# Peeled first batch with a shared wait helper that drops non-positive counts, and a reordered VectorE step in a raw Bass graph-attention kernel

A Trainium2 kernel in raw Bass, reviewed for correctness before it was run.

## The reference

~~~python
import numpy as np
import jax
import jax.numpy as jnp
def _softmax(x, axis=-1):
    return jax.nn.softmax(x, axis=axis)
def _gelu(x):
    return jax.nn.gelu(x, approximate=True)
def _silu(x):
    return jax.nn.silu(x)
def _sigmoid(x):
    return jax.nn.sigmoid(x)
def _layernorm(x, axis=-1, eps=1e-05):
    m = jnp.mean(x, axis=axis, keepdims=True)
    v = jnp.var(x, axis=axis, keepdims=True)
    return (x - m) / jnp.sqrt(v + eps)
def _scatter_add(tgt, idx, src, axis=0):
    return tgt.at[idx].add(src)
def _segment_sum(src, seg, n):
    return jax.ops.segment_sum(src, seg, n)
kernel_name = 'mk_adj_preln_d1_adj_r2_7eca2c'
def setup_inputs(seed: int=0):
    np.random.seed(seed)
    _w = jnp.asarray
    def _rec_inputs():
        import jax
        import jax.numpy as jnp
        _gk = jax.random.key(seed)
        x = -0.0002928 + 1 * jax.random.normal(jax.random.fold_in(_gk, 1), (8, 1024, 256), jnp.float32)
        _a = jax.random.bernoulli(jax.random.fold_in(_gk, 2), 0.00390625, (1024, 1024))
        _af = _a.astype(jnp.float32)
        adj = _af
        return (x, adj)
    x, adj = _rec_inputs()
    def _L0_gnn_setup():
        import jax, jax.numpy as jnp
        import numpy as np
        B, N, D, H = (4, 1024, 256, 8)
        HD = D // H
        key = jax.random.key(seed)
        ks = jax.random.split(key, 10)
        x = jax.random.normal(ks[0], (B, N, D), dtype=jnp.float32)
        adj = (jax.random.uniform(ks[1], (N, N)) < 0.1).astype(jnp.float32)
        s = 1.0 / np.sqrt(D)
        Wq = jax.random.normal(ks[2], (D, D), dtype=jnp.float32) * s
        Wk = jax.random.normal(ks[3], (D, D), dtype=jnp.float32) * s
        Wv = jax.random.normal(ks[4], (D, D), dtype=jnp.float32) * s
        Wo = jax.random.normal(ks[5], (D, D), dtype=jnp.float32) * s
        bq = jnp.zeros((D,), jnp.float32)
        bk = jnp.zeros((D,), jnp.float32)
        bv = jnp.zeros((D,), jnp.float32)
        bo = jnp.zeros((D,), jnp.float32)
        return {'x': x, 'adj': adj, 'Wq': Wq, 'bq': bq, 'Wk': Wk, 'bk': bk, 'Wv': Wv, 'bv': bv, 'Wo': Wo, 'bo': bo}
    _L0_gnn_all = _L0_gnn_setup()
    _L0_gnn_in = {k: v for k, v in _L0_gnn_all.items() if k in ('Wq', 'bq', 'Wk', 'bk', 'Wv', 'bv', 'Wo', 'bo')}
    del _L0_gnn_all
    return {'x': x, 'adj': adj, 'L0_gnn_Wq': _L0_gnn_in['Wq'], 'L0_gnn_bq': _L0_gnn_in['bq'], 'L0_gnn_Wk': _L0_gnn_in['Wk'], 'L0_gnn_bk': _L0_gnn_in['bk'], 'L0_gnn_Wv': _L0_gnn_in['Wv'], 'L0_gnn_bv': _L0_gnn_in['bv'], 'L0_gnn_Wo': _L0_gnn_in['Wo'], 'L0_gnn_bo': _L0_gnn_in['bo']}
def reference(x, adj, L0_gnn_Wq, L0_gnn_bq, L0_gnn_Wk, L0_gnn_bk, L0_gnn_Wv, L0_gnn_bv, L0_gnn_Wo, L0_gnn_bo):
    import jax
    import jax.numpy as jnp
    def _L0_gnn_ref(x, adj, Wq, bq, Wk, bk, Wv, bv, Wo, bo):
        import jax, jax.numpy as jnp
        import numpy as np
        B, N, D, H = (4, 1024, 256, 8)
        HD = D // H
        b, n, d = x.shape
        q = (x @ Wq + bq).reshape(b, n, H, HD)
        k = (x @ Wk + bk).reshape(b, n, H, HD)
        v = (x @ Wv + bv).reshape(b, n, H, HD)
        scores = jnp.einsum('bqhd,bkhd->bhqk', q, k) / jnp.sqrt(jnp.float32(HD))
        scores = scores + (1.0 - adj)[None, None, :, :] * -1000000000.0
        attn = jax.nn.softmax(scores, axis=-1)
        out = jnp.einsum('bhqk,bkhd->bqhd', attn, v).reshape(b, n, d)
        return out @ Wo + bo
    h = jnp.maximum(_layernorm(x, axis=-1), 0.0)
    x = x + _L0_gnn_ref(h, adj, L0_gnn_Wq, L0_gnn_bq, L0_gnn_Wk, L0_gnn_bk, L0_gnn_Wv, L0_gnn_bv, L0_gnn_Wo, L0_gnn_bo)
    return x
_drawn_inputs = setup_inputs
def setup_inputs(seed=0):
    import zlib
    import numpy as np
    out = dict(_drawn_inputs(seed))
    spreads = {'L0_gnn_bq': (0.0, 0.664),
     'L0_gnn_bk': (0.0, 0.8),
     'L0_gnn_bv': (0.0, 0.1),
     'L0_gnn_bo': (0.0, 0.1)}
    factors = {}
    for name, (base, spread) in spreads.items():
        noise = np.random.default_rng([zlib.crc32(name.encode()), seed]).standard_normal(out[name].shape)
        drawn = base * np.exp(spread * noise) if base else spread * noise
        out[name] = jnp.asarray(drawn.astype(out[name].dtype))
    for name, factor in factors.items():
        out[name] = (out[name] * factor).astype(out[name].dtype)
    return out
~~~

## The kernel before

This version passed the check below.

~~~python
from contextlib import ExitStack
import concourse.bass as bass
from concourse import mybir
F32 = mybir.dt.float32
F32R = mybir.dt.float32r
ALU = mybir.AluOpType
ACT = mybir.ActivationFunctionType
P = 128
DMA = 16
def graph_attention(nc, x, adj, Wq, bq, Wk, bk, Wv, bv, Wo, bo, out):
    B, N, D = x.shape
    HD = 32
    HG = P // HD
    G = D // P
    TILES = N // P
    QH = 512
    HALVES = N // QH
    QT = QH // P
    CHUNKS = G * HALVES
    CU = HG * QT
    U = CHUNKS * CU
    QUARTERS = N // 256
    AHEAD = 3
    RING = AHEAD + 1
    SCALE = -float(HD) ** -0.5
    REP = 4 * HG * DMA
    PREP = [("q", 1, 0, 0), ("k", (1, 0), 4, 0), ("v", (1, 0), 5, 0), ("v", (1, 1), 6, 0), ("k", (1, 1), 8, 0),
            ("q", 2, 14, 0), ("q", 3, 30, 0),
            ("h", 0, 32, 1), ("h", 1, 33, 1), ("h", 2, 40, 1), ("h", 3, 41, 1),
            ("k", (0, 0), 42, 1), ("v", (0, 0), 43, 1), ("v", (0, 1), 44, 1), ("k", (0, 1), 46, 1),
            ("o", (0, 0), 49, 0), ("o", (0, 1), 50, 0), ("q", 0, 52, 1),
            ("o", (1, 0), U, 0), ("o", (1, 1), U, 0)]
    FIRST = [("h", 0), ("h", 1), ("h", 2), ("h", 3), ("k", (0, 0)), ("k", (0, 1)),
             ("v", (0, 0)), ("v", (0, 1)), ("q", 0)]
    STATS_AT = {18: 0, 20: 1, 35: 2, 37: 3}
    NTH = {"h": {q: q + 1 for q in range(QUARTERS)},
           "qk": {("k", (0, 0)): 1, ("k", (0, 1)): 2, ("q", 0): 3, ("q", 1): 4, ("k", (1, 0)): 5, ("k", (1, 1)): 6,
                  ("q", 2): 7, ("q", 3): 8},
           "v": {(0, 0): 1, (0, 1): 2, (1, 0): 3, (1, 1): 4},
           "o": {(0, 0): 1, (0, 1): 2, (1, 0): 3, (1, 1): 4}}
    OPERANDS_FOR_CHUNK = [3, 4, 7, 8]
    def nth(b, what, arg):
        if what in "qk":
            return 8 * b + NTH["qk"][(what, arg)]
        return 4 * b + NTH[what][arg]
    def prep_at(s, last):
        return [(w, a, n) for w, a, at, n in PREP if at == s and not (last and n)]
    def wait_apart(eng, semaphore, value):
        eng.wait_ge(semaphore, value)
        eng.sem_inc(wait_passed, 1)
    with ExitStack() as ctx:
        def sb(name, shape, dt=F32):
            return ctx.enter_context(nc.sbuf_tensor(name, shape, dt))
        def ps(name, shape):
            return ctx.enter_context(nc.psum_tensor(name, shape, F32))
        def sem(name):
            return ctx.enter_context(nc.semaphore(name))
        mask = sb("mask", [P, TILES, N])
        k4 = [sb(f"k4_{g}", [P, HG, N], F32R) for g in range(G)]
        q4 = [sb(f"q4_{i}", [P, HG, QH], F32R) for i in range(2)]
        split_hi = sb("split_hi", [P, QH], F32R)
        split_lo = sb("split_lo", [P, QH], F32R)
        v_sb = [sb(f"v_{g}", [P, TILES, P]) for g in range(G)]
        ring = sb("ring", [P, RING, N])
        probs_t = sb("probs_t", [P, HG, TILES, QH])
        xh = sb("xh", [P, 2, 2, D])
        h_t = sb("h_t", [P, G, N])
        attn_t = sb("attn_t", [P, HALVES + 1, QH])
        res = sb("res", [P, 2, 2, D])
        wq_sb, wk_sb, wv_sb, wo_sb = (sb(n, [P, G, D]) for n in ("wq_sb", "wk_sb", "wv_sb", "wo_sb"))
        bq_sb, bk_sb = sb("bq_sb", [P, G]), sb("bk_sb", [P, G])
        bv_sb, bo_sb = sb("bv_sb", [P, D]), sb("bo_sb", [P, D])
        ident = sb("ident", [P, P])
        rowmin, rowsum, rowinv = (sb(n, [P, RING]) for n in ("rowmin", "rowsum", "rowinv"))
        stats = sb("stats", [P, 2, 6])
        moments = sb("moments", [P, 2, 2])
        var_eps, rstd, minus_half = (sb(n, [P, 2]) for n in ("var_eps", "rstd", "minus_half"))
        scores = [ps(f"scores_{i}", [P, N]) for i in range(2)]
        block_t = [ps(f"block_t_{i}", [P, QT * P]) for i in range(2)]
        attn = ps("attn", [P, QH])
        prep = ps("prep", [P, QH])
        adj_loaded = [sem(f"adj_loaded_{i}") for i in range(TILES)]
        wk_loaded, wq_loaded, wv_loaded, wo_loaded = (sem(f"w{n}_loaded") for n in "kqvo")
        biases_loaded = sem("biases_loaded")
        x_loaded = [sem(f"x_loaded_{i}") for i in range(2)]
        res_loaded = [sem(f"res_loaded_{i}") for i in range(2)]
        y_stored = [sem(f"y_stored_{i}") for i in range(2)]
        ident_zeroed, ident_ready = sem("ident_zeroed"), sem("ident_ready")
        half_ready, mask_ready, wq_scaled = sem("half_ready"), sem("mask_ready"), sem("wq_scaled")
        bn_done, aggr_done, var_ready, rstd_ready = (sem(n) for n in ("bn_done", "aggr_done", "var_ready", "rstd_ready"))
        xn_ready = sem("xn_ready")
        product = {"h": sem("h_product"), "qk": sem("qk_product"), "v": sem("v_product"), "o": sem("o_product")}
        h_ready, hi_ready, split_ready, v_ready, y_ready = (
            sem(n) for n in ("h_ready", "hi_ready", "split_ready", "v_ready", "y_ready"))
        spread_done = sem("spread_done")
        res_biased = sem("res_biased")
        scores_ready = sem("scores_ready")
        masked_ready = sem("masked_ready")
        exp_ready = sem("exp_ready")
        inv_ready = sem("inv_ready")
        probs_ready = sem("probs_ready")
        block_ready = [sem(f"block_ready_{i}") for i in range(2)]
        block_taken = [sem(f"block_taken_{i}") for i in range(2)]
        half_used = [sem(f"half_used_{i}") for i in range(2)]
        attn_taken = sem("attn_taken")
        wait_passed = sem("wait_passed")
        def unit(u):
            return u // (HALVES * CU), u // CU % HALVES, u // QT % HG, u % QT
        def quarter_view(t, b, q):
            return t[b, q * 256:(q + 1) * 256, :].rearrange("(t p) d -> p t d", p=P)
        block = ctx.enter_context(nc.Block())
        @block.sync
        def _(sp):
            def spread(b, what, arg, first=False):
                wait_apart(sp, split_ready, nth(b, what, arg))
                if not first:
                    back = CU * (arg - 1) if what == "q" else HALVES * CU * (arg[0] - 1)
                    wait_apart(sp, scores_ready, U * b + back)
                for j in range(HG):
                    for r in range(4):
                        if what == "k":
                            part = (split_hi, split_hi, split_lo, split_lo)[r]
                            dst = k4[arg[0]][r * HD:(r + 1) * HD, j, arg[1] * QH:(arg[1] + 1) * QH]
                        else:
                            part = (split_hi, split_lo)[r % 2]
                            dst = q4[arg % 2][r * HD:(r + 1) * HD, j, :]
                        sp.dma_start(dst.bitcast(F32), part[j * HD:(j + 1) * HD, :].bitcast(F32)).then_inc(spread_done, DMA)
            def load_x(b, q):
                sp.dma_start(xh[:, q % 2, :, :], quarter_view(x, b, q)).then_inc(x_loaded[q % 2], DMA)
            def load_res(b, half):
                for p in range(2):
                    wait_apart(sp, y_stored[p], DMA * (2 * b + half))
                    sp.dma_start(res[:, p, :, :], quarter_view(x, b, 2 * half + p)).then_inc(res_loaded[p], DMA)
            def store_y(b, half):
                for p in range(2):
                    wait_apart(sp, y_ready, nth(b, "o", (half, p)))
                    sp.dma_start(quarter_view(out, b, 2 * half + p), res[:, p, :, :]).then_inc(y_stored[p], DMA)
            load_x(0, 0)
            load_x(0, 1)
            for v, t in ((bq, bq_sb), (bk, bk_sb)):
                sp.dma_start(t[:, :], v.rearrange("(g p) -> p g", p=P),
                             allow_slow_non_contiguous=True).then_inc(biases_loaded, DMA)
            for v, t in ((bv, bv_sb), (bo, bo_sb)):
                sp.dma_start(t[:, :], v.partition_broadcast(P)).then_inc(biases_loaded, DMA)
            for q in (2, 3):
                wait_apart(sp, product["h"], nth(0, "h", q - 2))
                load_x(0, q)
            for what, arg in FIRST:
                if what in "qk":
                    spread(0, what, arg, first=True)
            def batch(b, last):
                spread(b, "q", 1)
                spread(b, "k", (1, 0))
                spread(b, "k", (1, 1))
                if not last:
                    wait_apart(sp, product["h"], nth(b, "h", QUARTERS - 1))
                    load_x(b + 1, 0)
                    load_x(b + 1, 1)
                spread(b, "q", 2)
                load_res(b, 0)
                spread(b, "q", 3)
                if not last:
                    for q in (2, 3):
                        wait_apart(sp, product["h"], nth(b + 1, "h", q - 2))
                        load_x(b + 1, q)
                    spread(b + 1, "k", (0, 0))
                    spread(b + 1, "k", (0, 1))
                store_y(b, 0)
                load_res(b, 1)
                if not last:
                    spread(b + 1, "q", 0)
                store_y(b, 1)
            with sp.Fori(0, B - 1) as b:
                batch(b, False)
            batch(B - 1, True)
            for p in range(2):
                sp.wait_ge(y_stored[p], DMA * 2 * B)
        @block.tensor
        def _(pe):
            def prep_product(b, what, arg):
                if what == "h":
                    pe.wait_ge(xn_ready, nth(b, "h", arg))
                    for c in range(G):
                        for t in range(2):
                            mm = pe.transpose(prep[:, (2 * c + t) * P:(2 * c + t + 1) * P],
                                              xh[:, arg % 2, t, c * P:(c + 1) * P], ident[:, :])
                    mm.then_inc(product["h"], 1)
                elif what in "qk":
                    g, half = divmod(arg, HALVES) if what == "q" else arg
                    w = wq_sb if what == "q" else wk_sb
                    for c in range(G):
                        mm = pe.matmul(prep[:, :], w[:, c, g * P:(g + 1) * P], h_t[:, c, half * QH:(half + 1) * QH],
                                       start=(c == 0), stop=(c == G - 1))
                    mm.then_inc(product["qk"], 1)
                elif what == "v":
                    g, half = arg
                    for t in range(QT):
                        at = half * QH + t * P
                        for c in range(G):
                            mm = pe.matmul(prep[:, t * P:(t + 1) * P], h_t[:, c, at:at + P],
                                           wv_sb[:, c, g * P:(g + 1) * P], start=(c == 0), stop=(c == G - 1))
                    mm.then_inc(product["v"], 1)
                else:
                    half, pair = arg
                    pe.wait_ge(attn_taken, CHUNKS * b + HALVES + half + 1)
                    for t in range(2):
                        at = (2 * pair + t) * P
                        for g in range(G):
                            mm = pe.matmul(prep[:, t * D:(t + 1) * D], attn_t[:, half if g == 0 else HALVES, at:at + P],
                                           wo_sb[:, g, :], start=(g == 0), stop=(g == G - 1))
                    mm.then_inc(product["o"], 1)
            def prep_bank_free(b, what, arg):
                free = {"h": h_ready, "q": split_ready, "k": split_ready, "v": v_ready, "o": y_ready}[what]
                pe.wait_ge(free, nth(b, what, arg))
            def score(b, u, first=False):
                g, half, j, qt = unit(u)
                if u % CU == 0:
                    pe.wait_ge(spread_done, REP * (8 * b + OPERANDS_FOR_CHUNK[u // CU]))
                if not (first and u < 2):
                    pe.wait_ge(masked_ready, U * b + u - 1)
                for n in range(N // QH):
                    mm = pe.matmul(scores[u % 2][:, n * QH:(n + 1) * QH], q4[half][:, j, qt * P:(qt + 1) * P],
                                   k4[g][:, j, n * QH:(n + 1) * QH], start=True, stop=True)
                mm.then_inc(scores_ready, 1)
            def transposes(b, u):
                pe.wait_ge(probs_ready, U * b + u + 1)
                for i in range(2):
                    pe.wait_ge(block_taken[i], U * b + u)
                    for t in range(QT):
                        at = (i * QT + t) * P
                        mm = pe.transpose(block_t[i][:, t * P:(t + 1) * P], ring[:, u % RING, at:at + P], ident[:, :])
                    mm.then_inc(block_ready[i], 1)
            def attend(b, c):
                for i in range(2):
                    pe.wait_ge(block_taken[i], U * b + CU * (c + 1))
                pe.wait_ge(v_ready, nth(b, "v", (c // HALVES, 1)))
                pe.wait_ge(attn_taken, CHUNKS * b + c)
                for kt in range(TILES):
                    for j in range(HG):
                        mm = pe.matmul(attn[j * HD:(j + 1) * HD, :], v_sb[c // HALVES][:, kt, j * HD:(j + 1) * HD],
                                       probs_t[:, j, kt, :], start=(kt == 0), stop=(kt == TILES - 1))
                    if kt % QT == QT - 1:
                        mm.then_inc(half_used[kt // QT], 1)
            pe.wait_ge(ident_ready, 1)
            for n, (what, arg) in enumerate(FIRST):
                if n > 0:
                    prep_bank_free(0, *FIRST[n - 1])
                if (what, arg) == ("k", (0, 0)):
                    pe.wait_ge(wk_loaded, DMA)
                if (what, arg) == ("v", (0, 0)):
                    pe.wait_ge(wv_loaded, DMA)
                if (what, arg) == ("q", 0):
                    pe.wait_ge(wq_scaled, 1)
                prep_product(0, what, arg)
            pe.wait_ge(wo_loaded, DMA)
            for u in range(AHEAD):
                score(0, u, first=True)
            def batch(b, last):
                before = None
                for s in range(U):
                    if s + AHEAD < U:
                        score(b, s + AHEAD)
                    elif s < U - 1 and not last:
                        score(b + 1, s + AHEAD - U)
                    for what, arg, n in prep_at(s, last):
                        if before is None:
                            prep_bank_free(b, "q", 0)
                            pe.wait_ge(y_ready, 4 * b)
                        else:
                            prep_bank_free(*before)
                        before = (b + n, what, arg)
                        prep_product(*before)
                    if s % CU == 0 and s > 0:
                        attend(b, s // CU - 1)
                    transposes(b, s)
                if not last:
                    score(b + 1, AHEAD - 1)
                attend(b, CHUNKS - 1)
                for what, arg, n in prep_at(U, last):
                    prep_bank_free(*before)
                    before = (b, what, arg)
                    prep_product(*before)
            with pe.Fori(0, B - 1) as b:
                batch(b, False)
            batch(B - 1, True)
        @block.vector
        def _(dve):
            def moments_of(b, q):
                dve.wait_ge(x_loaded[q % 2], DMA * (2 * b + q // 2 + 1))
                for t in range(2):
                    bn = dve.bn_stats(stats[:, t, :], xh[:, q % 2, t, :])
                bn.then_inc(bn_done, 1)
                wait_apart(dve, bn_done, nth(b, "h", q))
                for t in range(2):
                    aggr = dve.bn_aggr(moments[:, t, :], stats[:, t, :])
                aggr.then_inc(aggr_done, 1)
                dve.wait_ge(aggr_done, nth(b, "h", q))
                dve.tensor_scalar(var_eps[:, :], moments[:, :, 1], 1e-5, None, ALU.add).then_inc(var_ready, 1)
            def normalise_x(b, q):
                dve.wait_ge(rstd_ready, nth(b, "h", q))
                for t in range(2):
                    ts = dve.tensor_scalar(xh[:, q % 2, t, :], xh[:, q % 2, t, :], moments[:, t, 0:1], rstd[:, t:t + 1],
                                           ALU.subtract, ALU.mult)
                ts.then_inc(xn_ready, 1)
            def prep_out(b, what, arg, first=False):
                if what in "qk":
                    g = arg // HALVES if what == "q" else arg[0]
                    dve.wait_ge(hi_ready, nth(b, what, arg))
                    dve.scalar_tensor_tensor(out=split_lo[:, :], in0=prep[:, :],
                                             scalar=(bq_sb if what == "q" else bk_sb)[:, g:g + 1],
                                             in1=split_hi[:, :].bitcast(F32),
                                             op0=ALU.add, op1=ALU.subtract).then_inc(split_ready, 1)
                elif what == "v":
                    g, half = arg
                    dve.wait_ge(product["v"], nth(b, what, arg))
                    if not first:
                        dve.wait_ge(half_used[1], CHUNKS * b + HALVES * (g - 1))
                    bias = bv_sb[:, g * P:(g + 1) * P].unsqueeze(1).broadcast_to([P, QT, P])
                    dve.tensor_tensor(v_sb[g][:, half * QT:(half + 1) * QT, :],
                                      prep[:, :].rearrange("p (t n) -> p t n", n=P), bias, ALU.add).then_inc(v_ready, 1)
                elif what == "o":
                    half, pair = arg
                    dve.wait_ge(product["o"], nth(b, what, arg))
                    dve.wait_ge(res_biased, nth(b, what, arg))
                    dve.tensor_tensor(res[:, pair, :, :], prep[:, :].rearrange("p (t n) -> p t n", n=D),
                                      res[:, pair, :, :], ALU.add).then_inc(y_ready, 1)
            def mask_and_min(b, u, first=False):
                g, half, j, qt = unit(u)
                dve.wait_ge(mask_ready, half * QT + qt + 1)
                if not first:
                    dve.wait_ge(block_ready[1], U * b + u + 1 - RING)
                wait_apart(dve, scores_ready, U * b + u + 1)
                slot = u % RING
                dve.tensor_tensor_reduce(ring[:, slot, :], scores[u % 2][:, :], mask[:, half * QT + qt, :], 1.0, 3.4e38,
                                         ALU.add, ALU.min, rowmin[:, slot:slot + 1]).then_inc(masked_ready, 1)
            def invert_sum(b, u):
                dve.wait_ge(exp_ready, U * b + u + 1)
                slot = u % RING
                dve.reciprocal(rowinv[:, slot:slot + 1], rowsum[:, slot:slot + 1]).then_inc(inv_ready, 1)
            def take_block(b, u):
                g, half, j, qt = unit(u)
                dve.wait_ge(block_ready[0], U * b + u + 1)
                if u % CU == 0:
                    dve.wait_ge(half_used[0], CHUNKS * b + u // CU)
                dve.tensor_copy(probs_t[:, j, 0:QT, qt * P:(qt + 1) * P],
                                block_t[0][:, :].rearrange("p (t n) -> p t n", n=P)).then_inc(block_taken[0], 1)
            for q in range(QUARTERS):
                moments_of(0, q)
                normalise_x(0, q)
            dve.wait_ge(wq_loaded, DMA)
            dve.wait_ge(biases_loaded, 4 * DMA)
            dve.tensor_scalar(bq_sb[:, :], bq_sb[:, :], SCALE, None, ALU.mult)
            dve.tensor_scalar(wq_sb[:, :, :], wq_sb[:, :, :], SCALE, None, ALU.mult).then_inc(wq_scaled, 1)
            dve.wait_ge(wq_scaled, 1)
            for what, arg in FIRST:
                prep_out(0, what, arg, first=True)
            for u in range(AHEAD):
                mask_and_min(0, u, first=True)
            for u in range(AHEAD - 1):
                invert_sum(0, u)
            def batch(b, last):
                for s in range(U):
                    if s == U - 1:
                        take_block(b, s)
                    for at, todo in ((s + AHEAD, mask_and_min), (s + AHEAD - 1, invert_sum)):
                        if at < U:
                            todo(b, at)
                        elif not last:
                            todo(b + 1, at - U)
                    if s < U - 1:
                        take_block(b, s)
                    for what, arg, n in prep_at(s, last):
                        prep_out(b + n, what, arg)
                    if not last:
                        if s in STATS_AT:
                            moments_of(b + 1, STATS_AT[s])
                        if s - 1 in STATS_AT:
                            normalise_x(b + 1, STATS_AT[s - 1])
                for what, arg, n in prep_at(U, last):
                    prep_out(b, what, arg)
            with dve.Fori(0, B - 1) as b:
                batch(b, False)
            batch(B - 1, True)
        @block.scalar
        def _(act):
            def prep_out(b, what, arg, first=False):
                if what == "h":
                    act.wait_ge(product["h"], nth(b, what, arg))
                    act.activation(h_t[:, :, arg * 256:(arg + 1) * 256], prep[:, :].rearrange("p (c n) -> p c n", c=G),
                                   ACT.Relu).then_inc(h_ready, 1)
                elif what in "qk":
                    g = arg // HALVES if what == "q" else arg[0]
                    act.wait_ge(product["qk"], nth(b, what, arg))
                    if not (first and nth(0, what, arg) == 1):
                        act.wait_ge(spread_done, REP * (nth(b, what, arg) - 1))
                    act.activation(split_hi[:, :], prep[:, :], ACT.Identity,
                                   bias=(bq_sb if what == "q" else bk_sb)[:, g:g + 1]).then_inc(hi_ready, 1)
            def exponential(b, u):
                act.wait_ge(masked_ready, U * b + u + 1)
                slot = u % RING
                act.activation(ring[:, slot, :], ring[:, slot, :], ACT.Exp, bias=rowmin[:, slot:slot + 1], scale=-1.0,
                               accum_out=rowsum[:, slot:slot + 1]).then_inc(exp_ready, 1)
            def take_block(b, u):
                g, half, j, qt = unit(u)
                act.wait_ge(block_ready[1], U * b + u + 1)
                if u % CU == 0:
                    act.wait_ge(half_used[1], CHUNKS * b + u // CU)
                act.copy(probs_t[:, j, QT:TILES, qt * P:(qt + 1) * P],
                         block_t[1][:, :].rearrange("p (t n) -> p t n", n=P)).then_inc(block_taken[1], 1)
            def take_attn(b, c):
                act.wait_ge(half_used[1], CHUNKS * b + c + 1)
                act.copy(attn_t[:, min(c, HALVES), :], attn[:, :]).then_inc(attn_taken, 1)
            for i in range(TILES):
                act.dma_start(mask[:, i, :], adj[i * P:(i + 1) * P, :]).then_inc(adj_loaded[i], DMA)
            for n, (what, arg) in enumerate(FIRST):
                if n == QUARTERS:
                    act.wait_ge(biases_loaded, 4 * DMA)
                    act.wait_ge(wq_scaled, 1)
                prep_out(0, what, arg, first=True)
            for u in range(AHEAD):
                exponential(0, u)
            def batch(b, last):
                for s in range(U):
                    busy = s % CU == 0 or prep_at(s, last)
                    if not busy:
                        take_block(b, s)
                    if s + AHEAD < U:
                        exponential(b, s + AHEAD)
                    elif not last:
                        exponential(b + 1, s + AHEAD - U)
                    for what, arg, n in prep_at(s, last):
                        prep_out(b + n, what, arg)
                    if s % CU == 0 and s > 0:
                        take_attn(b, s // CU - 1)
                    if busy:
                        take_block(b, s)
                take_attn(b, CHUNKS - 1)
            with act.Fori(0, B - 1) as b:
                batch(b, False)
            batch(B - 1, True)
        @block.gpsimd
        def _(pool):
            def root(b, q):
                pool.wait_ge(var_ready, nth(b, "h", q))
                pool.tensor_tensor(rstd[:, :], var_eps[:, :], minus_half[:, :], ALU.pow).then_inc(rstd_ready, 1)
            def divide(b, u):
                wait_apart(pool, inv_ready, U * b + u + 1)
                slot = u % RING
                pool.tensor_scalar(ring[:, slot, :], ring[:, slot, :], rowinv[:, slot:slot + 1], 1.0,
                                   ALU.mult, ALU.mult).then_inc(probs_ready, 1)
            def bias_res(b, half):
                for p in range(2):
                    pool.wait_ge(res_loaded[p], DMA * (2 * b + half + 1))
                    bias = bo_sb[:, :].unsqueeze(1).broadcast_to([P, 2, D])
                    pool.tensor_tensor(res[:, p, :, :], res[:, p, :, :], bias, ALU.add).then_inc(res_biased, 1)
            for w, t, loaded in ((Wk, wk_sb, wk_loaded), (Wq, wq_sb, wq_loaded), (Wv, wv_sb, wv_loaded),
                                 (Wo, wo_sb, wo_loaded)):
                pool.dma_start(t[:, :, :], w.rearrange("(c p) n -> p c n", p=P)).then_inc(loaded, DMA)
            pool.memset(minus_half[:, :], -0.5).then_inc(half_ready, 1)
            pool.memset(ident[:, :], 0.0).then_inc(ident_zeroed, 1)
            pool.wait_ge(ident_zeroed, 1)
            pool.affine_select(out=ident[:, :], in_=ident[:, :], compare_op=ALU.not_equal, fill=1.0, base=0,
                               pattern=[[-1, P]], channel_multiplier=1).then_inc(ident_ready, 1)
            pool.wait_ge(half_ready, 1)
            for q in range(QUARTERS):
                root(0, q)
            for i in range(TILES):
                pool.wait_ge(adj_loaded[i], DMA)
                pool.tensor_scalar(mask[:, i, :], mask[:, i, :], -1.0, -1e9, ALU.add, ALU.mult).then_inc(mask_ready, 1)
            pool.wait_ge(biases_loaded, 4 * DMA)
            def batch(b, last):
                for u in range(U):
                    divide(b, u)
                    at = u - AHEAD + 1
                    if at in STATS_AT and not last:
                        root(b + 1, STATS_AT[at])
                    if u in (3 * CU - 6, U - 6):
                        bias_res(b, u // (3 * CU))
            with pool.Fori(0, B - 1) as b:
                batch(b, False)
            batch(B - 1, True)
_INS = ["x", "adj", "L0_gnn_Wq", "L0_gnn_bq", "L0_gnn_Wk", "L0_gnn_bk", "L0_gnn_Wv", "L0_gnn_bv", "L0_gnn_Wo", "L0_gnn_bo"]
def kernel(**inputs):
    import numpy as _np
    import concourse.bacc as _bacc
    from concourse import mybir as _mybir
    from concourse.bass_utils import run_bass_kernel_spmd as _run
    nc = _bacc.Bacc("TRN2", target_bir_lowering=False, num_devices=1)
    arrays, args = {}, []
    for name in _INS:
        a = _np.ascontiguousarray(inputs[name])
        arrays[f"in_{name}_dram"] = a
        args.append(nc.dram_tensor(f"in_{name}_dram", a.shape, _mybir.dt.from_np(a.dtype), kind="ExternalInput").ap())
    shape = arrays["in_x_dram"].shape
    args.append(nc.dram_tensor("out_0_dram", shape, _mybir.dt.float32, kind="ExternalOutput").ap())
    graph_attention(nc, *args)
    r = _run(nc, [arrays], core_ids=[0])
    return r.results[0]["out_0_dram"]
~~~

## The change

The change removes the `first` flags and `wait_apart` and routes the batch-dependent waits through one helper, `wait_for`, which emits nothing when the count is a Python integer of zero or less. Batch 0 is unrolled ahead of each engine's loop, so its trivially true waits vanish at build time and the loop covers batches 1 to B-2. In each VectorE step, the PSUM block is now taken before the reciprocal of a later row sum, so that TensorE gets its block bank back sooner.

~~~diff
--- before.py
+++ after.py
@@ -44,11 +44,14 @@
             return 8 * b + NTH["qk"][(what, arg)]
         return 4 * b + NTH[what][arg]
     def prep_at(s, last):
         return [(w, a, n) for w, a, at, n in PREP if at == s and not (last and n)]
-    def wait_apart(eng, semaphore, value):
-        eng.wait_ge(semaphore, value)
-        eng.sem_inc(wait_passed, 1)
+    def wait_for(eng, semaphore, count, apart=False):
+        if isinstance(count, int) and count <= 0:
+            return
+        eng.wait_ge(semaphore, count)
+        if apart:
+            eng.sem_inc(wait_passed, 1)
     with ExitStack() as ctx:
         def sb(name, shape, dt=F32):
             return ctx.enter_context(nc.sbuf_tensor(name, shape, dt))
         def ps(name, shape):
@@ -110,13 +113,12 @@
             return t[b, q * 256:(q + 1) * 256, :].rearrange("(t p) d -> p t d", p=P)
         block = ctx.enter_context(nc.Block())
         @block.sync
         def _(sp):
-            def spread(b, what, arg, first=False):
-                wait_apart(sp, split_ready, nth(b, what, arg))
-                if not first:
-                    back = CU * (arg - 1) if what == "q" else HALVES * CU * (arg[0] - 1)
-                    wait_apart(sp, scores_ready, U * b + back)
+            def spread(b, what, arg):
+                wait_for(sp, split_ready, nth(b, what, arg), apart=True)
+                back = CU * (arg - 1) if what == "q" else HALVES * CU * (arg[0] - 1)
+                wait_for(sp, scores_ready, U * b + back, apart=True)
                 for j in range(HG):
                     for r in range(4):
                         if what == "k":
                             part = (split_hi, split_hi, split_lo, split_lo)[r]
@@ -128,13 +130,13 @@
             def load_x(b, q):
                 sp.dma_start(xh[:, q % 2, :, :], quarter_view(x, b, q)).then_inc(x_loaded[q % 2], DMA)
             def load_res(b, half):
                 for p in range(2):
-                    wait_apart(sp, y_stored[p], DMA * (2 * b + half))
+                    wait_for(sp, y_stored[p], DMA * (2 * b + half), apart=True)
                     sp.dma_start(res[:, p, :, :], quarter_view(x, b, 2 * half + p)).then_inc(res_loaded[p], DMA)
             def store_y(b, half):
                 for p in range(2):
-                    wait_apart(sp, y_ready, nth(b, "o", (half, p)))
+                    wait_for(sp, y_ready, nth(b, "o", (half, p)), apart=True)
                     sp.dma_start(quarter_view(out, b, 2 * half + p), res[:, p, :, :]).then_inc(y_stored[p], DMA)
             load_x(0, 0)
             load_x(0, 1)
             for v, t in ((bq, bq_sb), (bk, bk_sb)):
@@ -142,45 +144,46 @@
                              allow_slow_non_contiguous=True).then_inc(biases_loaded, DMA)
             for v, t in ((bv, bv_sb), (bo, bo_sb)):
                 sp.dma_start(t[:, :], v.partition_broadcast(P)).then_inc(biases_loaded, DMA)
             for q in (2, 3):
-                wait_apart(sp, product["h"], nth(0, "h", q - 2))
+                wait_for(sp, product["h"], nth(0, "h", q - 2), apart=True)
                 load_x(0, q)
             for what, arg in FIRST:
                 if what in "qk":
-                    spread(0, what, arg, first=True)
+                    spread(0, what, arg)
             def batch(b, last):
                 spread(b, "q", 1)
                 spread(b, "k", (1, 0))
                 spread(b, "k", (1, 1))
                 if not last:
-                    wait_apart(sp, product["h"], nth(b, "h", QUARTERS - 1))
+                    wait_for(sp, product["h"], nth(b, "h", QUARTERS - 1), apart=True)
                     load_x(b + 1, 0)
                     load_x(b + 1, 1)
                 spread(b, "q", 2)
                 load_res(b, 0)
                 spread(b, "q", 3)
                 if not last:
                     for q in (2, 3):
-                        wait_apart(sp, product["h"], nth(b + 1, "h", q - 2))
+                        wait_for(sp, product["h"], nth(b + 1, "h", q - 2), apart=True)
                         load_x(b + 1, q)
                     spread(b + 1, "k", (0, 0))
                     spread(b + 1, "k", (0, 1))
                 store_y(b, 0)
                 load_res(b, 1)
                 if not last:
                     spread(b + 1, "q", 0)
                 store_y(b, 1)
-            with sp.Fori(0, B - 1) as b:
+            batch(0, False)
+            with sp.Fori(1, B - 1) as b:
                 batch(b, False)
             batch(B - 1, True)
             for p in range(2):
                 sp.wait_ge(y_stored[p], DMA * 2 * B)
         @block.tensor
         def _(pe):
             def prep_product(b, what, arg):
                 if what == "h":
-                    pe.wait_ge(xn_ready, nth(b, "h", arg))
+                    wait_for(pe, xn_ready, nth(b, "h", arg))
                     for c in range(G):
                         for t in range(2):
                             mm = pe.transpose(prep[:, (2 * c + t) * P:(2 * c + t + 1) * P],
                                               xh[:, arg % 2, t, c * P:(c + 1) * P], ident[:, :])
@@ -201,41 +204,40 @@
                                            wv_sb[:, c, g * P:(g + 1) * P], start=(c == 0), stop=(c == G - 1))
                     mm.then_inc(product["v"], 1)
                 else:
                     half, pair = arg
-                    pe.wait_ge(attn_taken, CHUNKS * b + HALVES + half + 1)
+                    wait_for(pe, attn_taken, CHUNKS * b + HALVES + half + 1)
                     for t in range(2):
                         at = (2 * pair + t) * P
                         for g in range(G):
                             mm = pe.matmul(prep[:, t * D:(t + 1) * D], attn_t[:, half if g == 0 else HALVES, at:at + P],
                                            wo_sb[:, g, :], start=(g == 0), stop=(g == G - 1))
                     mm.then_inc(product["o"], 1)
             def prep_bank_free(b, what, arg):
                 free = {"h": h_ready, "q": split_ready, "k": split_ready, "v": v_ready, "o": y_ready}[what]
-                pe.wait_ge(free, nth(b, what, arg))
-            def score(b, u, first=False):
+                wait_for(pe, free, nth(b, what, arg))
+            def score(b, u):
                 g, half, j, qt = unit(u)
                 if u % CU == 0:
-                    pe.wait_ge(spread_done, REP * (8 * b + OPERANDS_FOR_CHUNK[u // CU]))
-                if not (first and u < 2):
-                    pe.wait_ge(masked_ready, U * b + u - 1)
+                    wait_for(pe, spread_done, REP * (8 * b + OPERANDS_FOR_CHUNK[u // CU]))
+                wait_for(pe, masked_ready, U * b + u - 1)
                 for n in range(N // QH):
                     mm = pe.matmul(scores[u % 2][:, n * QH:(n + 1) * QH], q4[half][:, j, qt * P:(qt + 1) * P],
                                    k4[g][:, j, n * QH:(n + 1) * QH], start=True, stop=True)
                 mm.then_inc(scores_ready, 1)
             def transposes(b, u):
-                pe.wait_ge(probs_ready, U * b + u + 1)
+                wait_for(pe, probs_ready, U * b + u + 1)
                 for i in range(2):
-                    pe.wait_ge(block_taken[i], U * b + u)
+                    wait_for(pe, block_taken[i], U * b + u)
                     for t in range(QT):
                         at = (i * QT + t) * P
                         mm = pe.transpose(block_t[i][:, t * P:(t + 1) * P], ring[:, u % RING, at:at + P], ident[:, :])
                     mm.then_inc(block_ready[i], 1)
             def attend(b, c):
                 for i in range(2):
-                    pe.wait_ge(block_taken[i], U * b + CU * (c + 1))
-                pe.wait_ge(v_ready, nth(b, "v", (c // HALVES, 1)))
-                pe.wait_ge(attn_taken, CHUNKS * b + c)
+                    wait_for(pe, block_taken[i], U * b + CU * (c + 1))
+                wait_for(pe, v_ready, nth(b, "v", (c // HALVES, 1)))
+                wait_for(pe, attn_taken, CHUNKS * b + c)
                 for kt in range(TILES):
                     for j in range(HG):
                         mm = pe.matmul(attn[j * HD:(j + 1) * HD, :], v_sb[c // HALVES][:, kt, j * HD:(j + 1) * HD],
                                        probs_t[:, j, kt, :], start=(kt == 0), stop=(kt == TILES - 1))
@@ -253,9 +255,9 @@
                     pe.wait_ge(wq_scaled, 1)
                 prep_product(0, what, arg)
             pe.wait_ge(wo_loaded, DMA)
             for u in range(AHEAD):
-                score(0, u, first=True)
+                score(0, u)
             def batch(b, last):
                 before = None
                 for s in range(U):
                     if s + AHEAD < U:
@@ -264,9 +266,9 @@
                         score(b + 1, s + AHEAD - U)
                     for what, arg, n in prep_at(s, last):
                         if before is None:
                             prep_bank_free(b, "q", 0)
-                            pe.wait_ge(y_ready, 4 * b)
+                            wait_for(pe, y_ready, 4 * b)
                         else:
                             prep_bank_free(*before)
                         before = (b + n, what, arg)
                         prep_product(*before)
@@ -279,70 +281,69 @@
                 for what, arg, n in prep_at(U, last):
                     prep_bank_free(*before)
                     before = (b, what, arg)
                     prep_product(*before)
-            with pe.Fori(0, B - 1) as b:
+            batch(0, False)
+            with pe.Fori(1, B - 1) as b:
                 batch(b, False)
             batch(B - 1, True)
         @block.vector
         def _(dve):
             def moments_of(b, q):
-                dve.wait_ge(x_loaded[q % 2], DMA * (2 * b + q // 2 + 1))
+                wait_for(dve, x_loaded[q % 2], DMA * (2 * b + q // 2 + 1))
                 for t in range(2):
                     bn = dve.bn_stats(stats[:, t, :], xh[:, q % 2, t, :])
                 bn.then_inc(bn_done, 1)
-                wait_apart(dve, bn_done, nth(b, "h", q))
+                wait_for(dve, bn_done, nth(b, "h", q), apart=True)
                 for t in range(2):
                     aggr = dve.bn_aggr(moments[:, t, :], stats[:, t, :])
                 aggr.then_inc(aggr_done, 1)
-                dve.wait_ge(aggr_done, nth(b, "h", q))
+                wait_for(dve, aggr_done, nth(b, "h", q))
                 dve.tensor_scalar(var_eps[:, :], moments[:, :, 1], 1e-5, None, ALU.add).then_inc(var_ready, 1)
             def normalise_x(b, q):
-                dve.wait_ge(rstd_ready, nth(b, "h", q))
+                wait_for(dve, rstd_ready, nth(b, "h", q))
                 for t in range(2):
                     ts = dve.tensor_scalar(xh[:, q % 2, t, :], xh[:, q % 2, t, :], moments[:, t, 0:1], rstd[:, t:t + 1],
                                            ALU.subtract, ALU.mult)
                 ts.then_inc(xn_ready, 1)
-            def prep_out(b, what, arg, first=False):
+            def prep_out(b, what, arg):
                 if what in "qk":
                     g = arg // HALVES if what == "q" else arg[0]
-                    dve.wait_ge(hi_ready, nth(b, what, arg))
+                    wait_for(dve, hi_ready, nth(b, what, arg))
                     dve.scalar_tensor_tensor(out=split_lo[:, :], in0=prep[:, :],
                                              scalar=(bq_sb if what == "q" else bk_sb)[:, g:g + 1],
                                              in1=split_hi[:, :].bitcast(F32),
                                              op0=ALU.add, op1=ALU.subtract).then_inc(split_ready, 1)
                 elif what == "v":
                     g, half = arg
-                    dve.wait_ge(product["v"], nth(b, what, arg))
-                    if not first:
-                        dve.wait_ge(half_used[1], CHUNKS * b + HALVES * (g - 1))
+                    wait_for(dve, product["v"], nth(b, what, arg))
+                    wait_for(dve, half_used[1], CHUNKS * b + HALVES * (g - 1))
                     bias = bv_sb[:, g * P:(g + 1) * P].unsqueeze(1).broadcast_to([P, QT, P])
                     dve.tensor_tensor(v_sb[g][:, half * QT:(half + 1) * QT, :],
                                       prep[:, :].rearrange("p (t n) -> p t n", n=P), bias, ALU.add).then_inc(v_ready, 1)
                 elif what == "o":
                     half, pair = arg
-                    dve.wait_ge(product["o"], nth(b, what, arg))
-                    dve.wait_ge(res_biased, nth(b, what, arg))
+                    wait_for(dve, product["o"], nth(b, what, arg))
+                    wait_for(dve, res_biased, nth(b, what, arg))
                     dve.tensor_tensor(res[:, pair, :, :], prep[:, :].rearrange("p (t n) -> p t n", n=D),
                                       res[:, pair, :, :], ALU.add).then_inc(y_ready, 1)
-            def mask_and_min(b, u, first=False):
+            def mask_and_min(b, u):
                 g, half, j, qt = unit(u)
                 dve.wait_ge(mask_ready, half * QT + qt + 1)
-                if not first:
-                    dve.wait_ge(block_ready[1], U * b + u + 1 - RING)
-                wait_apart(dve, scores_ready, U * b + u + 1)
+                wait_for(dve, block_ready[1], U * b + u + 1 - RING)
+                wait_for(dve, scores_ready, U * b + u + 1, apart=True)
                 slot = u % RING
                 dve.tensor_tensor_reduce(ring[:, slot, :], scores[u % 2][:, :], mask[:, half * QT + qt, :], 1.0, 3.4e38,
                                          ALU.add, ALU.min, rowmin[:, slot:slot + 1]).then_inc(masked_ready, 1)
             def invert_sum(b, u):
-                dve.wait_ge(exp_ready, U * b + u + 1)
+                wait_for(dve, exp_ready, U * b + u + 1)
                 slot = u % RING
                 dve.reciprocal(rowinv[:, slot:slot + 1], rowsum[:, slot:slot + 1]).then_inc(inv_ready, 1)
             def take_block(b, u):
                 g, half, j, qt = unit(u)
-                dve.wait_ge(block_ready[0], U * b + u + 1)
+                wait_for(dve, block_ready[0], U * b + u + 1)
                 if u % CU == 0:
-                    dve.wait_ge(half_used[0], CHUNKS * b + u // CU)
+                    wait_for(dve, half_used[0], CHUNKS * b + u // CU)
                 dve.tensor_copy(probs_t[:, j, 0:QT, qt * P:(qt + 1) * P],
                                 block_t[0][:, :].rearrange("p (t n) -> p t n", n=P)).then_inc(block_taken[0], 1)
             for q in range(QUARTERS):
                 moments_of(0, q)
@@ -352,24 +353,27 @@
             dve.tensor_scalar(bq_sb[:, :], bq_sb[:, :], SCALE, None, ALU.mult)
             dve.tensor_scalar(wq_sb[:, :, :], wq_sb[:, :, :], SCALE, None, ALU.mult).then_inc(wq_scaled, 1)
             dve.wait_ge(wq_scaled, 1)
             for what, arg in FIRST:
-                prep_out(0, what, arg, first=True)
+                prep_out(0, what, arg)
             for u in range(AHEAD):
-                mask_and_min(0, u, first=True)
+                mask_and_min(0, u)
             for u in range(AHEAD - 1):
                 invert_sum(0, u)
             def batch(b, last):
                 for s in range(U):
                     if s == U - 1:
                         take_block(b, s)
-                    for at, todo in ((s + AHEAD, mask_and_min), (s + AHEAD - 1, invert_sum)):
-                        if at < U:
-                            todo(b, at)
-                        elif not last:
-                            todo(b + 1, at - U)
+                    if s + AHEAD < U:
+                        mask_and_min(b, s + AHEAD)
+                    elif not last:
+                        mask_and_min(b + 1, s + AHEAD - U)
                     if s < U - 1:
                         take_block(b, s)
+                    if s + AHEAD - 1 < U:
+                        invert_sum(b, s + AHEAD - 1)
+                    elif not last:
+                        invert_sum(b + 1, s + AHEAD - 1 - U)
                     for what, arg, n in prep_at(s, last):
                         prep_out(b + n, what, arg)
                     if not last:
                         if s in STATS_AT:
@@ -377,47 +381,47 @@
                         if s - 1 in STATS_AT:
                             normalise_x(b + 1, STATS_AT[s - 1])
                 for what, arg, n in prep_at(U, last):
                     prep_out(b, what, arg)
-            with dve.Fori(0, B - 1) as b:
+            batch(0, False)
+            with dve.Fori(1, B - 1) as b:
                 batch(b, False)
             batch(B - 1, True)
         @block.scalar
         def _(act):
-            def prep_out(b, what, arg, first=False):
+            def prep_out(b, what, arg):
                 if what == "h":
-                    act.wait_ge(product["h"], nth(b, what, arg))
+                    wait_for(act, product["h"], nth(b, what, arg))
                     act.activation(h_t[:, :, arg * 256:(arg + 1) * 256], prep[:, :].rearrange("p (c n) -> p c n", c=G),
                                    ACT.Relu).then_inc(h_ready, 1)
                 elif what in "qk":
                     g = arg // HALVES if what == "q" else arg[0]
-                    act.wait_ge(product["qk"], nth(b, what, arg))
-                    if not (first and nth(0, what, arg) == 1):
-                        act.wait_ge(spread_done, REP * (nth(b, what, arg) - 1))
+                    wait_for(act, product["qk"], nth(b, what, arg))
+                    wait_for(act, spread_done, REP * (nth(b, what, arg) - 1))
                     act.activation(split_hi[:, :], prep[:, :], ACT.Identity,
                                    bias=(bq_sb if what == "q" else bk_sb)[:, g:g + 1]).then_inc(hi_ready, 1)
             def exponential(b, u):
-                act.wait_ge(masked_ready, U * b + u + 1)
+                wait_for(act, masked_ready, U * b + u + 1)
                 slot = u % RING
                 act.activation(ring[:, slot, :], ring[:, slot, :], ACT.Exp, bias=rowmin[:, slot:slot + 1], scale=-1.0,
                                accum_out=rowsum[:, slot:slot + 1]).then_inc(exp_ready, 1)
             def take_block(b, u):
                 g, half, j, qt = unit(u)
-                act.wait_ge(block_ready[1], U * b + u + 1)
+                wait_for(act, block_ready[1], U * b + u + 1)
                 if u % CU == 0:
-                    act.wait_ge(half_used[1], CHUNKS * b + u // CU)
+                    wait_for(act, half_used[1], CHUNKS * b + u // CU)
                 act.copy(probs_t[:, j, QT:TILES, qt * P:(qt + 1) * P],
                          block_t[1][:, :].rearrange("p (t n) -> p t n", n=P)).then_inc(block_taken[1], 1)
             def take_attn(b, c):
-                act.wait_ge(half_used[1], CHUNKS * b + c + 1)
+                wait_for(act, half_used[1], CHUNKS * b + c + 1)
                 act.copy(attn_t[:, min(c, HALVES), :], attn[:, :]).then_inc(attn_taken, 1)
             for i in range(TILES):
                 act.dma_start(mask[:, i, :], adj[i * P:(i + 1) * P, :]).then_inc(adj_loaded[i], DMA)
             for n, (what, arg) in enumerate(FIRST):
                 if n == QUARTERS:
                     act.wait_ge(biases_loaded, 4 * DMA)
                     act.wait_ge(wq_scaled, 1)
-                prep_out(0, what, arg, first=True)
+                prep_out(0, what, arg)
             for u in range(AHEAD):
                 exponential(0, u)
             def batch(b, last):
                 for s in range(U):
@@ -434,24 +438,25 @@
                         take_attn(b, s // CU - 1)
                     if busy:
                         take_block(b, s)
                 take_attn(b, CHUNKS - 1)
-            with act.Fori(0, B - 1) as b:
+            batch(0, False)
+            with act.Fori(1, B - 1) as b:
                 batch(b, False)
             batch(B - 1, True)
         @block.gpsimd
         def _(pool):
             def root(b, q):
-                pool.wait_ge(var_ready, nth(b, "h", q))
+                wait_for(pool, var_ready, nth(b, "h", q))
                 pool.tensor_tensor(rstd[:, :], var_eps[:, :], minus_half[:, :], ALU.pow).then_inc(rstd_ready, 1)
             def divide(b, u):
-                wait_apart(pool, inv_ready, U * b + u + 1)
+                wait_for(pool, inv_ready, U * b + u + 1, apart=True)
                 slot = u % RING
                 pool.tensor_scalar(ring[:, slot, :], ring[:, slot, :], rowinv[:, slot:slot + 1], 1.0,
                                    ALU.mult, ALU.mult).then_inc(probs_ready, 1)
             def bias_res(b, half):
                 for p in range(2):
-                    pool.wait_ge(res_loaded[p], DMA * (2 * b + half + 1))
+                    wait_for(pool, res_loaded[p], DMA * (2 * b + half + 1))
                     bias = bo_sb[:, :].unsqueeze(1).broadcast_to([P, 2, D])
                     pool.tensor_tensor(res[:, p, :, :], res[:, p, :, :], bias, ALU.add).then_inc(res_biased, 1)
             for w, t, loaded in ((Wk, wk_sb, wk_loaded), (Wq, wq_sb, wq_loaded), (Wv, wv_sb, wv_loaded),
                                  (Wo, wo_sb, wo_loaded)):
@@ -475,9 +480,10 @@
                     if at in STATS_AT and not last:
                         root(b + 1, STATS_AT[at])
                     if u in (3 * CU - 6, U - 6):
                         bias_res(b, u // (3 * CU))
-            with pool.Fori(0, B - 1) as b:
+            batch(0, False)
+            with pool.Fori(1, B - 1) as b:
                 batch(b, False)
             batch(B - 1, True)
 _INS = ["x", "adj", "L0_gnn_Wq", "L0_gnn_bq", "L0_gnn_Wk", "L0_gnn_bk", "L0_gnn_Wv", "L0_gnn_bv", "L0_gnn_Wo", "L0_gnn_bo"]
 def kernel(**inputs):
~~~

## The check

The check is the build for the chip, then a run in the instruction-level simulator with its race detector on. The run must end, and the outputs must be finite and agree with the reference within bounds. The ways it can end:

A. it passes
B. a data race: two accesses to the same memory (SBUF, PSUM or DRAM) that nothing orders, a PSUM bank conflict among them
C. a semaphore race: a wait that different increments can meet, or an increment or clear that is not ordered with a wait and can change what the wait sees
D. deadlock or hang: instructions wait on each other for ever, whether the build finds the cycle, the simulator stops, or the run times out
E. NaN or inf turns up in an output or on the way
F. wrong values: finite, but they differ from the reference by more than the check allows
G. a read of memory that was never written or still holds another tile's data, or an access out of bounds
H. the build refuses the kernel: no space, an operand or instruction that the hardware rules do not allow, or a check of the builder such as low-precision accumulation
I. the chip stops the program with an error

## The review, before the run

Constants: B=8, CU=16, U=64, CHUNKS=4, AHEAD=3, RING=4, REP=256.

**Loop coverage.** The old code ran `Fori(0, B - 1)` plus `batch(B - 1, True)`. The new code runs `batch(0, False)`, `Fori(1, B - 1)` for b=1..6, then batch 7. All five engines change alike, so every batch still runs once. Increment totals are unchanged except for `wait_passed`, which nobody waits on.

**Waits that now disappear.** `wait_for` returns only for a Python int `count <= 0`. A loop-variable expression always emits its wait. Each former `first` case:
- `score(0, u)`: `U * b + u - 1` gives -1, 0, 1. Units 0 and 1 skip, as `u < 2` did.
- `mask_and_min(0, u)`: `u + 1 - RING` gives -3, -2, -1. Unit 3 gives 0, and its ring slot is fresh.
- FIRST `spread`: k gives -32 and q 0 gives -16, so both skip. In batch 0, q 1 and k (1,*) give 0 and write `q4[1]` and `k4[1]`, which are untouched. q 2 waits for 16 and q 3 for 32.
- VectorE v: g=0 gives -2 and g=1 gives 0 in batch 0. For the next batch's g=0 it gives `4 - 2 = 2`, so chunks 0 and 1 have been attended.
- ScalarE q/k: `REP * (nth - 1)` is zero only for the very first k.
- `load_res(0, 0)`, `y_ready` at `4 * b`, `block_taken`, `attn_taken` and `half_used` skip only at zero, where nothing earlier exists to order.

The prep bank at batch 0's first product is still held by `prep_bank_free(b, "q", 0)`, that is `split_ready >= 3`, after the last FIRST product.

**VectorE reorder, the least trusted place.** A step is now mask(s+3), take(s), invert(s+2).
- take(s) needs transposes(s), then divide(s), then invert(s), which ran at step s-2, or before the loop for units 0 and 1.
- TensorE issues score(s+3) before transposes(s). That needs `masked_ready >= s+2`, meaning mask(s+1) from step s-2. Transposes(s) also need take(s-1) from both readers.
- A busy ScalarE step s-1 runs exponential(s+2) before its take. That needs mask(s+2) from VectorE step s-1, which precedes take(s).
- Nothing take(s) waits for depends on invert(s+1) or invert(s+2), so there is no cycle.

At the batch seam, step 62 does mask(b+1,1), take(62), invert(b+1,0). Step 63 keeps take(63) first, because TensorE scores unit 2 of the next batch only after transposes(63). In the last batch, step 61 still inverts row 63.

**GpSimd side work.** Root for `at` follows divide(at+2), whose reciprocal is issued at VectorE step `at`. `normalise_x` waits at step at+1, so this holds. `bias_res` at units 42 and 58 depends on SP loads, which need VectorE work no later than steps 14 and 50. Neither needs a delayed reciprocal.

**Buffer reuse.** Overwriting `rowinv` in slot u%4 is ordered by exp(u), mask(u), `block_ready[1]`, transposes(u-4) and divide(u-4). The `rowsum`, `rowmin` and `ring` slots follow the same chain. The swapped instructions share no memory: take reads `block_t[0]` and writes `probs_t`, while invert reads `rowsum` and writes `rowinv`.

**PSUM.** Scores use 4 banks, the blocks 2, attn 1 and prep 1, eight in all. Each keeps its taken, masked or ready semaphore. The Trainium skill's PSUM page says two engines must not share a bank and quadrant at once; the reorder adds no such overlap.

**DMA counts.** `spread_done` is still waited on in full rounds of 256. `x_loaded`, `res_loaded` and `y_stored` keep their full multiples of 16.

**Build.** No call to `wait_apart` and no `first=` argument remains. Batch-0 indexing takes static integers, as batch B-1 already did. Space and semaphores are unchanged; one more unrolled body lengthens each program. Arithmetic and dtypes are untouched.

Residual doubt is a nonzero loop start, or an ordering missed in the reorder.

Chances: A 93%, B 2%, C 1%, D 2%, E 0.3%, F 0.7%, G 0.3%, H 0.6%, I 0.1%.

Forecast: A

## The result

The version passed the check.

## Why

**The dropped waits.** `wait_for` returns early only on `if isinstance(count, int) and count <= 0:`. Every wait it drops was either skipped by a `first` flag in the passing version or stood there at a count of zero, which is met at once.

The `first` cases were:
- `score` units 0 and 1, with counts -1 and 0.
- `mask_and_min` units 0 to 2, with -3 to -1.
- The FIRST spreads, with -32 and -16.
- The FIRST v products, with -2.
- ScalarE's first k, with 0.

The zero cases in batch 0 include q 1, the k (1,·) spreads, v with g=1, and unit 3 of `mask_and_min`. No wait above zero is lost, and none that `first` used to skip comes back.

A test one unit looser, `count <= 1`, would have dropped `masked_ready >= 1` before score unit 2. TensorE could then overwrite `scores[0]` while VectorE still reads unit 0 from it (not run).

**The peel.** On each engine `batch(0, False)`, `Fori(1, B - 1)` and `batch(B - 1, True)` cover batches 0, 1 to 6, and 7, each once. Had one engine kept `Fori(0, B - 1)` after its peeled batch, it would have run batch 0 twice. Its counts would then have run ahead of what the other engines wait for (not run).

**The VectorE reorder.** A step is now mask(s+3), take(s), invert(s+2). The take waits on `wait_for(dve, block_ready[0], U * b + u + 1)`. That chain goes back through transposes(s), `probs_ready`, divide(s) and `inv_ready` to invert(s). VectorE issued invert(s) two steps earlier, or before batch 0 for that batch's units 0 and 1, so the reciprocal stands ahead of the take in code order.

The slack is two steps. If the same slot in the step held invert(s), VectorE would stand at take(s) with invert(s) behind it. The take would then wait on its own engine for ever (not run).

**The seam.** At step 62 mask(b+1, 1) needs score(b+1, 1). TensorE issues that score before transposes(62), and its one wait, `masked_ready` at `U * (b + 1)`, is for mask(b, 63) from step 60. At step 63 take(63) still comes first, as before.

**Reuse of `rowinv`.** Writing slot u % 4 follows exp(u), then mask(u), which waited on `wait_for(dve, block_ready[1], U * b + u + 1 - RING)`. That means transposes(u-4), and so divide(u-4), are done. The swapped instructions share no buffer.

**The side work.** Root for `at` follows divide(at+2) on GpSimd, whose reciprocal is issued in VectorE step `at` before `moments_of`. `normalise_x` waits one step later, so the later reciprocal closes no loop.

**What stays unsettled.** The pass shows that the whole change builds, ends and gives right values. No run isolates the helper, the peel or the reorder. Nothing shows whether the reorder saves time, or what role `sem_inc(wait_passed, 1)` plays; every former `wait_apart` call keeps it through `apart=True`, except where the wait itself is dropped.

## On a chip

No chip run is shown, so the gain from the earlier take and the cost of the longer unrolled programs are open. Numerics are open too: the Trainium skill's page "ScalarE: Activation LUTs" gives measured `Exp` errors of up to 165 ULP on trn2 for inputs in [1, 2), and nothing shown says whether the simulator reproduces them.

## The review in hindsight

The forecast was right. Two steps decided it. The first put numbers into every count that can fall to zero or below and compared them with the old `first` cases. The second traced take(s) back to invert(s) at step s-2, which ruled out a cycle in the reordered step.

It rightly named the reorder as the least trusted place and followed it through the batch seam, the busy ScalarE steps and the GpSimd side work. The nonzero loop start was left as residual doubt, which was fair, since nothing shown before the run settled how `Fori(1, B - 1)` builds.

One shorter argument was available. All waits dropped in batch 0 were already absent or at count zero in the version that passed, so the helper could be closed by comparing the two sets of waits instead of arguing each buffer fresh.

## What to carry to other kernels

When flags for the first trip give way to a rule on the count, list every count at the first trip with real numbers, and check that the rule drops only waits that were absent or at zero before. When a loop is peeled, check that every engine's program covers each trip exactly once. When instructions move within an in-order engine, trace each moved wait back through the other engines to the instruction it needs on the same engine, and confirm that it still stands earlier, at the seams between trips too.
